# Loading and folding the first MLP bias earlier, with the prologue's warm-up matmuls and the attention times-V schedule rearranged

A Trainium2 kernel in raw Bass, reviewed for correctness before it was run.

## The reference

~~~python
import numpy as np
import jax
import jax.numpy as jnp
def _softmax(x, axis=-1):
    return jax.nn.softmax(x, axis=axis)
def _gelu(x):
    return jax.nn.gelu(x, approximate=True)
def _silu(x):
    return jax.nn.silu(x)
def _sigmoid(x):
    return jax.nn.sigmoid(x)
def _layernorm(x, axis=-1, eps=1e-05):
    m = jnp.mean(x, axis=axis, keepdims=True)
    v = jnp.var(x, axis=axis, keepdims=True)
    return (x - m) / jnp.sqrt(v + eps)
def _scatter_add(tgt, idx, src, axis=0):
    return tgt.at[idx].add(src)
def _segment_sum(src, seg, n):
    return jax.ops.segment_sum(src, seg, n)
kernel_name = 'mk_conv_preact_d2_conv_nchw256_r2_3f93f1'
def setup_inputs(seed: int=0):
    np.random.seed(seed)
    _w = jnp.asarray
    def _rec_inputs():
        import jax
        import jax.numpy as jnp
        _gk = jax.random.key(seed)
        x = -0.0005207 + 1.001 * jax.random.normal(jax.random.fold_in(_gk, 1), (2, 128, 32, 32), jnp.float32)
        return x
    x = _rec_inputs()
    def _L0_conv_setup():
        import jax, jax.numpy as jnp
        import numpy as np
        CHANNELS = 128
        HEADS = 8
        HEAD_DIM = CHANNELS // HEADS
        SCALE = HEAD_DIM ** (-0.5)
        key = jax.random.key(seed)
        ks = jax.random.split(key, 9)
        x = jax.random.normal(ks[0], (2, CHANNELS, 32, 32), dtype=jnp.float32)
        def w(k):
            bound = 1.0 / np.sqrt(HEAD_DIM)
            return jax.random.uniform(k, (HEADS, HEAD_DIM, HEAD_DIM), dtype=jnp.float32, minval=-bound, maxval=bound)
        def b(k):
            bound = 1.0 / np.sqrt(HEAD_DIM)
            return jax.random.uniform(k, (HEADS, HEAD_DIM), dtype=jnp.float32, minval=-bound, maxval=bound)
        return {'x': x, 'Wq': w(ks[1]), 'bq': b(ks[2]), 'Wk': w(ks[3]), 'bk': b(ks[4]), 'Wv': w(ks[5]), 'bv': b(ks[6]), 'Wp': w(ks[7]), 'bp': b(ks[8])}
    _L0_conv_all = _L0_conv_setup()
    _L0_conv_in = {k: v for k, v in _L0_conv_all.items() if k in ('Wq', 'bq', 'Wk', 'bk', 'Wv', 'bv', 'Wp', 'bp')}
    del _L0_conv_all
    def _L1_conv_setup():
        import jax, jax.numpy as jnp
        import numpy as np
        from jax import lax
        B, DIM, H, W = (32, 128, 56, 56)
        HID = 4 * DIM
        EPS = 1e-06
        key = jax.random.key(seed)
        ks = jax.random.split(key, 8)
        x = jax.random.normal(ks[0], (B, DIM, H, W), dtype=jnp.float32)
        conv_w = jax.random.normal(ks[1], (DIM, 1, 7, 7), dtype=jnp.float32) * 0.05
        conv_b = jax.random.normal(ks[2], (DIM,), dtype=jnp.float32) * 0.01
        ln_g = jnp.ones((DIM,), dtype=jnp.float32)
        ln_b = jnp.zeros((DIM,), dtype=jnp.float32)
        w1 = jax.random.normal(ks[3], (DIM, HID), dtype=jnp.float32) * (1.0 / np.sqrt(DIM))
        b1 = jax.random.normal(ks[4], (HID,), dtype=jnp.float32) * 0.01
        w2 = jax.random.normal(ks[5], (HID, DIM), dtype=jnp.float32) * (1.0 / np.sqrt(HID))
        b2 = jax.random.normal(ks[6], (DIM,), dtype=jnp.float32) * 0.01
        return {'x': x, 'conv_w': conv_w, 'conv_b': conv_b, 'ln_g': ln_g, 'ln_b': ln_b, 'w1': w1, 'b1': b1, 'w2': w2, 'b2': b2}
    _L1_conv_all = _L1_conv_setup()
    _L1_conv_in = {k: v for k, v in _L1_conv_all.items() if k in ('conv_w', 'conv_b', 'ln_g', 'ln_b', 'w1', 'b1', 'w2', 'b2')}
    del _L1_conv_all
    return {'x': x, 'L0_conv_Wq': _L0_conv_in['Wq'], 'L0_conv_bq': _L0_conv_in['bq'], 'L0_conv_Wk': _L0_conv_in['Wk'], 'L0_conv_bk': _L0_conv_in['bk'], 'L0_conv_Wv': _L0_conv_in['Wv'], 'L0_conv_bv': _L0_conv_in['bv'], 'L0_conv_Wp': _L0_conv_in['Wp'], 'L0_conv_bp': _L0_conv_in['bp'], 'L1_conv_conv_w': _L1_conv_in['conv_w'], 'L1_conv_conv_b': _L1_conv_in['conv_b'], 'L1_conv_ln_g': _L1_conv_in['ln_g'], 'L1_conv_ln_b': _L1_conv_in['ln_b'], 'L1_conv_w1': _L1_conv_in['w1'], 'L1_conv_b1': _L1_conv_in['b1'], 'L1_conv_w2': _L1_conv_in['w2'], 'L1_conv_b2': _L1_conv_in['b2']}
def reference(x, L0_conv_Wq, L0_conv_bq, L0_conv_Wk, L0_conv_bk, L0_conv_Wv, L0_conv_bv, L0_conv_Wp, L0_conv_bp, L1_conv_conv_w, L1_conv_conv_b, L1_conv_ln_g, L1_conv_ln_b, L1_conv_w1, L1_conv_b1, L1_conv_w2, L1_conv_b2):
    import jax
    import jax.numpy as jnp
    def _L0_conv_ref(x, Wq, bq, Wk, bk, Wv, bv, Wp, bp):
        import jax, jax.numpy as jnp
        import numpy as np
        CHANNELS = 128
        HEADS = 8
        HEAD_DIM = CHANNELS // HEADS
        SCALE = HEAD_DIM ** (-0.5)
        b_, c, h, w = x.shape
        n = h * w
        xh = x.reshape(b_, HEADS, HEAD_DIM, n)
        proj = lambda W, bias, t: jnp.einsum('god,bgdn->bgon', W, t) + bias[None, :, :, None]
        q = proj(Wq, bq, xh)
        k = proj(Wk, bk, xh)
        v = proj(Wv, bv, xh)
        attn = jnp.einsum('bgdi,bgdj->bgij', q, k) * SCALE
        attn = jax.nn.softmax(attn, axis=-1)
        out = jnp.einsum('bgij,bgdj->bgdi', attn, v)
        out = proj(Wp, bp, out)
        return out.reshape(b_, c, h, w)
    def _L1_conv_ref(x, conv_w, conv_b, ln_g, ln_b, w1, b1, w2, b2):
        import jax, jax.numpy as jnp
        import numpy as np
        from jax import lax
        B, DIM, H, W = (32, 128, 56, 56)
        HID = 4 * DIM
        EPS = 1e-06
        dim = x.shape[1]
        y = lax.conv_general_dilated(x, conv_w, window_strides=(1, 1), padding=((3, 3), (3, 3)), dimension_numbers=('NCHW', 'OIHW', 'NCHW'), feature_group_count=dim)
        y = y + conv_b[None, :, None, None]
        y = jnp.transpose(y, (0, 2, 3, 1))
        mu = jnp.mean(y, axis=-1, keepdims=True)
        var = jnp.mean(jnp.square(y - mu), axis=-1, keepdims=True)
        y = (y - mu) * lax.rsqrt(var + EPS) * ln_g + ln_b
        h = jax.nn.gelu(jnp.einsum('bhwc,cf->bhwf', y, w1) + b1, approximate=False)
        y = jnp.einsum('bhwf,fc->bhwc', h, w2) + b2
        return jnp.transpose(y, (0, 3, 1, 2))
    def _gn(v, G=32, eps=1e-05):
        B_, C_, H_, W_ = v.shape
        g = v.reshape(B_, G, C_ // G, H_, W_)
        m = jnp.mean(g, axis=(2, 3, 4), keepdims=True)
        s = jnp.var(g, axis=(2, 3, 4), keepdims=True)
        return ((g - m) / jnp.sqrt(s + eps)).reshape(v.shape)
    def _ln_c(v, eps=1e-06):
        m = jnp.mean(v, axis=1, keepdims=True)
        s = jnp.var(v, axis=1, keepdims=True)
        return (v - m) / jnp.sqrt(s + eps)
    def _ln_t(v, eps=1e-05):
        m = jnp.mean(v, axis=-1, keepdims=True)
        s = jnp.var(v, axis=-1, keepdims=True)
        return (v - m) / jnp.sqrt(s + eps)
    def _to_tokens(v):
        B_, C_, H_, W_ = v.shape
        return v.reshape(B_, C_, H_ * W_).transpose(0, 2, 1)
    def _from_tokens(t, like):
        B_, C_, H_, W_ = like.shape
        return t.transpose(0, 2, 1).reshape(B_, C_, H_, W_)
    x = x + _L0_conv_ref(_gn(x), L0_conv_Wq, L0_conv_bq, L0_conv_Wk, L0_conv_bk, L0_conv_Wv, L0_conv_bv, L0_conv_Wp, L0_conv_bp)
    x = x + _L1_conv_ref(_gn(x), L1_conv_conv_w, L1_conv_conv_b, L1_conv_ln_g, L1_conv_ln_b, L1_conv_w1, L1_conv_b1, L1_conv_w2, L1_conv_b2)
    return x
_drawn_inputs = setup_inputs
def setup_inputs(seed=0):
    import zlib
    import numpy as np
    out = dict(_drawn_inputs(seed))
    spreads = {'L1_conv_ln_g': (1.0, 0.2), 'L1_conv_ln_b': (0.0, 0.1)}
    factors = {'L0_conv_bq': 8.0,
     'L0_conv_bk': 8.0,
     'L1_conv_conv_b': 3.369,
     'L1_conv_b1': 8.0,
     'L1_conv_b2': 6.578}
    for name, (base, spread) in spreads.items():
        noise = np.random.default_rng([zlib.crc32(name.encode()), seed]).standard_normal(out[name].shape)
        drawn = base * np.exp(spread * noise) if base else spread * noise
        out[name] = jnp.asarray(drawn.astype(out[name].dtype))
    for name, factor in factors.items():
        out[name] = (out[name] * factor).astype(out[name].dtype)
    return out
~~~

## The kernel before

This version passed the check below.

Parts that the change does not touch are left out, as marked.

~~~python
from contextlib import ExitStack
import concourse.bass as bass
from concourse import mybir
F32 = mybir.dt.float32
BF16 = mybir.dt.bfloat16
F32R = mybir.dt.float32r
ACT = mybir.ActivationFunctionType
ALU = mybir.AluOpType
AX = mybir.AxisListType
P = 128
B = 2
HEADS, D = 8, 16
SIDE = 32
N = SIDE * SIDE
T = B * HEADS
NT = N // P
HALF = N // 2
PARTS = 2
TERMS = 3
STACK = TERMS * D
ROWS = STACK + PARTS
GROUP_ROWS = 64
CELLS = 3
Q_ORDER = (0, 0, 1)
K_ORDER = (0, 1, 0)
SCALE = float(D) ** -0.5
VW = 32
PR = 4
KS = 7
PAD = KS // 2
WIDE = SIDE + 2 * PAD
PADDED = WIDE * WIDE
SHIFTS = 4
CG = P // SHIFTS
GROUPS = P // CG
SPAN = 2
TAPS = GROUPS * KS * SPAN
HID = 4 * P
FC = HID // P
PE_RUNS = (7, 10)
DVE_TAPS = (12, 14)
PE_TAPS = tuple(n // SPAN * KS + n % SPAN * SHIFTS for n in PE_RUNS)
PE_ROWS = tuple(-(-n // SPAN) for n in PE_RUNS)
POOL_TAPS = KS * KS - PE_TAPS[0] - DVE_TAPS[0]
PIECES = ((0, 0, N), (1, 0, HALF), (1, HALF, N))
OUTPUTS = PIECES[:-1] + ((1, HALF, HALF + N // 4), (1, HALF + N // 4, N))
SPLIT = tuple(max(SIDE // 2, SIDE // 2 + n - 1 - PAD) for n in PE_ROWS)
TOP = tuple(n + PAD for n in SPLIT)
GN_EPS = 1e-5
LN_EPS = 1e-6
(C_GROUP, C_WQ, C_WK) = range(0, 3 * P, P)
(V_BQ, V_BK, V_BP, V_CB, V_G, V_B, V_B2, V_B1) = range(3 * P, 3 * P + 8)
C_SOON = V_B1 + FC
(C_WV, C_WP, C_ID, C_CENTRE, C_MEAN, C_ONES, C_MASK) = range(C_SOON, C_SOON + 7 * P, P)
C_TAPS = C_MASK + CG
C_CONV = C_TAPS + TAPS
C_END = C_CONV + KS * KS
SUMS_INSIDE = 2 * (2 * KS - 2)
AHEAD = 2 * NT - 3
LATER = 2
UT_AT = 128
GN_AT = 384
TURN_AT = 4
BANKS = (4, 5, 7)
FINISH = {(HEADS, 6): ("oc", 0), (HEADS + 1, 0): ("oc", 1), (HEADS + 1, 2): ("proj", 0), (HEADS + 1, 6): ("proj", 1),
# ... lines 66 to 82 left out
def build(nc, x, wpack, bvrow, ones3, w1, w2, out):
    pad_dram = nc.dram_tensor("pad_dram", (P, PADDED + SHIFTS), F32, kind="Internal").ap()
# ... lines 85 to 87 left out
    with ExitStack() as ctx:
        def sb(name, shape, dt=F32):
            return ctx.enter_context(nc.sbuf_tensor(name, shape, dt))
        def sem(name):
            return ctx.enter_context(nc.semaphore(name))
# ... lines 93 to 134 left out
        ps = ctx.enter_context(nc.psum_tensor("ps", [P, 8, HALF], F32))
# ... lines 136 to 179 left out
        ones = w[:, C_ONES:C_ONES + P]
        def vec(c, n=1):
            return w[:, c:c + n]
        def image(tile):
# ... lines 184 to 215 left out
        def gn_half(v, n, c, source, *arrived):
            v.wait_ge(*arrived)
            nc.vector.bn_stats(gn_tiles[n][0][:, 6 * c:6 * c + 6],
                               source[:, c * HALF:(c + 1) * HALF]).then_inc(S("gn_stats"), 1)
        def gn_aggregate(v, n):
            v.wait_ge(S("gn_stats"), 2 * n + 2)
            nc.vector.bn_aggr(gn_tiles[n][1][:, :], gn_tiles[n][0][:, :]).then_inc(S("gn_chan"), 1)
        def gn_spread(v, n):
            _, chan, dev, spread, _, _, mean = gn_tiles[n]
            v.wait_ge(S("gn_mean"), n + 1)
            v.wait_ge(S("gn_chan"), n + 1)
            nc.vector.tensor_copy(mean[:, :], gn_out(n, 0)).then_inc(S("gn_mean2"), 1)
            v.wait_ge(S("gn_mean2"), n + 1)
            nc.vector.tensor_tensor(dev[:, :], chan[:, 0:1], mean[:, :], ALU.subtract).then_inc(S("gn_dev"), 1)
            v.wait_ge(S("gn_dev"), n + 1)
            nc.vector.scalar_tensor_tensor(out=spread[:, :], in0=dev[:, :], scalar=dev[:, 0:1], in1=chan[:, 1:2],
                                           op0=ALU.mult, op1=ALU.add).then_inc(S("gn_spread"), 1)
        def gn_vareps(v, n):
            v.wait_ge(S("gn_var"), n + 1)
            nc.vector.tensor_scalar(gn_tiles[n][4][:, :], gn_out(n, 1), GN_EPS, None, ALU.add)\
                .then_inc(S("gn_ve"), 1)
        def gn_shift(v, n):
            rs, mean = gn_tiles[n][5:7]
            v.wait_ge(S("gn_rstd"), n + 1)
            nc.vector.tensor_scalar(nshift[:, n - B:n - B + 1], mean[:, 0:1], rs[:, 0:1], -1.0, ALU.mult, ALU.mult)\
                .then_inc(S("gn_shift"), 1)
        def gn_apply(v, n, source, dest, done):
            rs, mean = gn_tiles[n][5:7]
            v.wait_ge(S("gn_rstd"), n + 1)
            nc.vector.tensor_scalar(dest, source, mean[:, 0:1], rs[:, 0:1],
                                    ALU.subtract, ALU.mult).then_inc(done, 1)
        def gn_pe_mean(t, n):
# ... lines 248 to 275 left out
            for half in range(2):
                queue.wait_ge(S(f"conv{half}", 0), 1)
            for s in shifts:
                for g in range(GROUPS):
                    queue.dma_start(xr[s * CG:(s + 1) * CG, g, lo:hi], xpad[g * CG:(g + 1) * CG, lo + s:hi + s])\
                        .then_inc(S(f"rep{h}", 1), 16)
        @block.sync
        def _(sp):
            for c in range(2):
                cols = slice(c * HALF, (c + 1) * HALF)
                sp.dma_start(xs[:, 0, cols], x[0][:, cols]).then_inc(S(f"x_half{c}"), 16)
            sp.dma_start(w[:, 0:C_SOON], wpack[:, 0:C_SOON]).then_inc(S("w_soon"), 16)
            sp.dma_start(xs[:, 1, :], x[1]).then_inc(S("x_1"), 16)
            sp.dma_start(w[:, C_SOON:C_END], wpack[:, C_SOON:C_END]).then_inc(S("w"), 16)
            sp.dma_start(bv[:, :], bvrow.rearrange("a p -> p a")).then_inc(S("bv"), 16)
            for n in range(PARTS):
                stack(sp, 0, 0, n)
            stack(sp, 1, 0, 0, (2,))
            stack(sp, 1, 0, 1)
            for i in range(2):
                for n in range(PARTS):
                    stack(sp, i, 1, n)
            sp.dma_start(w1s[:, :], w1).then_inc(S("w12"), 16)
            sp.dma_start(w2s[:, :, :], w2.rearrange("(f p) c -> p f c", p=P)).then_inc(S("w12"), 16)
            sp.wait_ge(S("minus"), 1)
            for r in range(2):
                sp.dma_start(
                    ks[r * GROUP_ROWS + STACK:r * GROUP_ROWS + ROWS, :].bitcast(F32).rearrange("p (a n) -> p a n", n=N),
                    minus[:, :].rearrange("p (a n) -> p a n", a=1).broadcast_to([PARTS, CELLS, N]))\
                    .then_inc(S("kones"), 16)
            for t in range(2, 4):
                for n in range(PARTS):
                    stack(sp, 0, t, n)
                    stack(sp, 1, t, n)
            def row_max(s):
                sp.wait_ge(mt_done, s + 1)
                sp.dma_start(qs[rows_of(s) + STACK:rows_of(s) + ROWS, cell_of(s):cell_of(s) + N].bitcast(F32)
                             .rearrange("r (i p) -> r i p", p=P),
                             mrows[:, s % 2, :].bitcast(F32)).then_inc(s_mrow[s % 2], 16)
            def next_stack(t):
                if t not in (2, 3, 4, 6):
                    sp.wait_ge(st_ready, 2 * NT * (last_in_cell(t) + 1))
                for n in range(PARTS):
                    stack(sp, 0, t, n)
                    stack(sp, 1, t, n)
            def send_pad(b, h):
                lo, hi = ends(b, h)
                sp.wait_ge(S("xpad", b), h + 1)
                sp.dma_start(pad_dram[:, lo + h * (SHIFTS - 1):hi + SHIFTS - 1],
                             xpad[:, lo + h * (SHIFTS - 1):hi + SHIFTS - 1]).then_inc(S(f"pad_sent{h}", b), 16)
            def fill(b, h):
                lo, hi = ends(b, h)
                sp.wait_ge(S(f"pad_sent{h}", b), 16)
                for s in range(SHIFTS):
                    sp.dma_start(xr[s * CG:(s + 1) * CG, :, lo:hi],
                                 pad_dram[:, lo + s:hi + s].rearrange("(g c) n -> c g n", c=CG))\
                        .then_inc(S(f"rep{h}", b), 16)
            row_max(0)
            for t in range(1, T):
# ... lines 335 to 342 left out
                elif t == T - 3:
                    fill(0, 1)
            fill_directly(sp, 0, range(SHIFTS))
            fill_directly(sp, 1, range(SHIFTS // 2))
            for k, (b, lo, hi) in enumerate(OUTPUTS):
                sp.wait_ge(S("fin"), k + 1)
                sp.dma_start(out[b][:, lo:hi], fin[b][:, lo:hi]).then_inc(S("out"), 16)
            sp.wait_ge(S("out"), 16 * len(OUTPUTS))
        @block.gpsimd
        def _(g):
# ... lines 353 to 371 left out
                nc.gpsimd.tensor_tensor(low, mx[:, r, :], high, ALU.subtract).then_inc(m_step, 1)
            def low_part(i):
                g.wait_ge(S(f"part{i}0", 1), 1)
                g.wait_ge(S(f"copied{i}"), 1)
                nc.gpsimd.tensor_tensor(hl[:, 1, i, 1, :], hl[:, 1, i, 1, :].bitcast(F32), hl[:, 1, i, 0, :].bitcast(F32),
                                        ALU.subtract).then_inc(S(f"part{i}1", 1), 1)
            split_max(0)
            for i in range(2):
                low_part(i)
            split_max(1)
            nc.gpsimd.memset(xpad[:, :], 0.0).then_inc(S("xpad0"), 1)
            nc.gpsimd.tensor_tensor(
                wt[:, :, :], w[:, C_TAPS:C_CONV].rearrange("p (m a) -> p m a", a=1).broadcast_to([P, TAPS, CG]),
                w[:, C_MASK:C_MASK + CG].rearrange("p (a c) -> p a c", a=1).broadcast_to([P, TAPS, CG]),
                ALU.mult).then_inc(S("wt"), 1)
            g.wait_ge(S("w12"), 32)
            nc.gpsimd.tensor_scalar(w1g[:, :], w1s[:, :], vec(V_G), 0.0, ALU.mult, ALU.add).then_inc(S("w1g"), 1)
            def added(out, a, b):
                n = steps[0]
                if n:
                    g.wait_ge(S("inside"), n)
                else:
                    g.wait_ge(S("w"), 16)
                if b is None:
                    nc.gpsimd.tensor_scalar(out, a, 1.0, 0.0, ALU.mult, ALU.add).then_inc(S("inside"), 1)
                else:
                    nc.gpsimd.tensor_tensor(out, a, b, ALU.add).then_inc(S("inside"), 1)
                steps[0] += 1
            def sums_inside(line, tap, spread, middle):
                added(line(0), tap(PAD), tap(PAD + 1))
                for d in range(PAD + 2, KS):
# ... lines 403 to 420 left out
            def pad_image():
                g.wait_ge(S("xpad0"), 1)
                g.wait_ge(S("projected"), 2)
                nc.gpsimd.tensor_tensor(inner, image(xs[:, 0, :]), image(oc[:, 0, :]), ALU.add).then_inc(S("xpad", 0), 2)
                g.wait_ge(S("xpad", 0), 2)
                nc.gpsimd.tensor_copy(image(x1[:, 0, :]), inner).then_inc(S("x1", 0), 1)
            def conv_taps(lo, hi):
                for k in range(lo, hi):
                    tap = PE_TAPS[0] + DVE_TAPS[0] + k
                    if k == 0:
                        g.wait_ge(S("xpad", 0), 2)
                        nc.gpsimd.tensor_scalar(image(acc_pool), window(0, tap), weight(tap), 0.0, ALU.mult, ALU.add)\
                            .then_inc(S("pool_tap"), 1)
                    else:
                        g.wait_ge(S("pool_tap"), k)
                        nc.gpsimd.tensor_scalar(image(product), window(0, tap), weight(tap), 0.0, ALU.mult, ALU.add)\
                            .then_inc(S("pool_product"), 1)
                        g.wait_ge(S("pool_product"), k)
                        nc.gpsimd.tensor_tensor(acc_pool, acc_pool, product, ALU.add).then_inc(S("pool_tap"), 1)
            def ln_pow(k):
                g.wait_ge(S("ln_ve"), k + 1)
# ... lines 442 to 466 left out
        def _(a):
# ... lines 468 to 527 left out
            def copy_oc(c):
                a.wait_ge(S("ot_T", 0), c + 1)
                nc.scalar.activation(oc[:, 0, c * HALF:(c + 1) * HALF], bank("oc", c), ACT.Copy).then_inc(S("oc", 0), 1)
            def copy_proj(c):
                a.wait_ge(S("bout"), 1)
# ... lines 533 to 552 left out
            for t in range(T):
                head(t, also.get(t, {}))
            def gelus(k, first=0, end=FC):
                b, lo, hi = PIECES[k]
                for f in range(first, end):
                    a.wait_ge(S("hid"), FC * k + f + 1)
                    a.wait_ge(S("b1"), 1)
                    nc.scalar.activation(hid[b][:, f, lo:hi], sm[f % 2][:, lo:hi], ACT.Gelu,
                                         bias=b1s[:, f:f + 1]).then_inc(S("gelu"), 1)
            copy_u(T - 1)
            ln_centred(0)
            a.wait_ge(S("ot_T", 1), 1)
            nc.scalar.activation(oc[:, 1, 0:HALF], lower[:, 0:HALF], ACT.Copy).then_inc(S("oc", 1), 1)
            gelus(0)
            a.wait_ge(S("rep0", 1), 16 * SHIFTS * GROUPS)
# ... lines 568 to 575 left out
            gelus(2)
        @block.vector
        def _(v):
            def low_part(i, c):
                v.wait_ge(S(f"part{i}0", 0), c + 1)
                cols = slice(c * HALF, (c + 1) * HALF)
                nc.vector.scalar_tensor_tensor(out=hl[:, 0, i, 1, cols], in0=sm[i][:, cols], scalar=vec(V_BQ + i),
                                               in1=hl[:, 0, i, 0, cols].bitcast(F32), op0=ALU.add, op1=ALU.subtract)\
                    .then_inc(S(f"part{i}1", 0), 1)
            for c in range(2):
# ... lines 586 to 589 left out
            gn_apply(v, 0, xs[:, 0, :], xn[:, 0, :], S("xn", 0))
            for c in range(2):
                gn_half(v, 1, c, xs[:, 1, :], S("x_1"), 16)
            gn_aggregate(v, 1)
            v.wait_ge(S("w_soon"), 16)
            low_part(0, 0)
            gn_spread(v, 1)
            low_part(0, 1)
            low_part(1, 0)
            gn_vareps(v, 1)
            low_part(1, 1)
            gn_apply(v, 1, xs[:, 1, :], xn[:, 1, :], S("xn", 1))
            v.wait_ge(S("value_bias"), 1)
            nc.vector.tensor_tensor(bout[:, :], mi[:, GN_AT + 4 * B:GN_AT + 4 * B + 1], vec(V_BP), ALU.add)\
                .then_inc(S("bout"), 1)
            def maxima(s, i):
                v.wait_ge(s_ready, NT * s + (i + 1))
                if i == 0 and s >= 2:
                    v.wait_ge(m_step, 2 * s - 2)
                nc.vector.tensor_reduce(mx[:, s % 2, i:i + 1], sm[(NT * s + i) % 2], AX.X, ALU.max).then_inc(max_done, 1)
            def normalise(t):
                r = t % 2
                if t < T - 2:
                    v.wait_ge(us_ready, t + 1)
                else:
                    v.wait_ge(ot_ready, t + 1)
                nc.vector.reciprocal(rden[:, r, :, :], otp_of(t)[:, :, :, D]).then_inc(rd_ready, 1)
                v.wait_ge(rd_ready, t + 1)
                nc.vector.tensor_tensor(
                    ot[:, :, t * D:(t + 1) * D].rearrange("p (q k) d -> p q k d", k=2),
                    otp_of(t)[:, :, :, 0:D],
                    rden[:, r, :, :].rearrange("p q (k a) -> p q k a", a=1).broadcast_to([P, 4, 2, D]), ALU.mult).then_inc(ot_done, 1)
            def head(t, also={}):
                for j in range(NT):
                    maxima(*divmod(NT * t + j + AHEAD, NT))
                    if j == TURN_AT and t:
                        normalise(t - 1)
                    if j in also:
                        also[j]()
            def conv_taps(k, lo, hi=None):
# ... lines 630 to 632 left out
                for n in range(lo, DVE_TAPS[b] if hi is None else min(hi, DVE_TAPS[b])):
                    tap = PE_TAPS[b] + n
                    if n == 0:
                        v.wait_ge(S("xpad", b), 2)
                        if b == 0:
                            v.wait_ge(S("stack", T - 1), 16 * 2 * TERMS)
                        nc.vector.tensor_scalar(sums, window(k, tap), weight(tap), 0.0, ALU.mult, ALU.add)\
                            .then_inc(S("dve_tap", b), 1)
                    else:
                        v.wait_ge(S("dve_tap", b), before + n)
                        nc.vector.scalar_tensor_tensor(out=sums, in0=window(k, tap), scalar=weight(tap), in1=sums,
                                                       op0=ALU.mult, op1=ALU.add).then_inc(S("dve_tap", b), 1)
            def conv_sum(k):
                b, lo, hi = PIECES[k]
                rs = gn_tiles[B + b][5][:, 0:1]
                v.wait_ge(S("dve_tap", b), DVE_TAPS[b] * (k - b + 1))
                if b == 0:
                    v.wait_ge(S("pool_tap"), POOL_TAPS)
                    nc.vector.tensor_tensor(acc[0], acc[0], acc_pool, ALU.add).then_inc(S("acc"), 1)
                    v.wait_ge(S("acc"), 1)
                v.wait_ge(S("border"), b + 1)
                nc.vector.scalar_tensor_tensor(out=acc[b][:, lo:hi], in0=acc[b][:, lo:hi], scalar=rs, in1=diag[:, lo:hi],
                                               op0=ALU.mult, op1=ALU.add).then_inc(S("scaled"), 1)
                v.wait_ge(S("scaled"), k + 1)
                v.wait_ge(S(f"conv{lo // HALF}", b), 1)
                v.wait_ge(S(f"conv{hi // HALF - 1}", b), 1)
                nc.vector.scalar_tensor_tensor(out=y[b][:, lo:hi], in0=conv_out[:, lo:hi], scalar=rs, in1=acc[b][:, lo:hi],
                                               op0=ALU.mult, op1=ALU.add).then_inc(S("y"), 1)
            def ln_copy(k):
                v.wait_ge(S("ln_var"), k + 1)
                nc.vector.tensor_copy(variance[:, k, 0:quarter(k)], var_out(k)).then_inc(S("ln_row"), 1)
            def ln_eps(k):
                v.wait_ge(S("ln_turned"), k + 1)
                nc.vector.tensor_scalar(vareps[:, k, 0:tiles(k)], var_turned(k), LN_EPS, None, ALU.add)\
                    .then_inc(S("ln_ve"), 1)
            def ln_diag(k):
                v.wait_ge(S("ln_rstd"), k + 1)
                if k:
                    v.wait_ge(S("scale"), k)
                nc.vector.tensor_tensor(
                    diag[:, 0:tiles(k) * P].rearrange("p (i c) -> p i c", c=P),
                    ident.rearrange("p (a c) -> p a c", a=1).broadcast_to([P, tiles(k), P]),
                    rstd[:, k, 0:tiles(k)].rearrange("p (i a) -> p i a", a=1).broadcast_to([P, tiles(k), P]), ALU.mult)\
                    .then_inc(S("diag"), 1)
            def ln_apply(k):
                b, lo, hi = PIECES[k]
                v.wait_ge(S("scale"), k + 1)
                v.wait_ge(S("yc"), k + 1)
                nc.vector.tensor_tensor(yn[:, b, lo:hi], yc[b][:, lo:hi], scale_out(k)[:, 0:hi - lo], ALU.mult)\
                    .then_inc(S("yn"), 1)
            def output(k):
                for b, lo, hi in OUTPUTS[k:] if k == len(PIECES) - 1 else OUTPUTS[k:k + 1]:
                    v.wait_ge(S("mlp"), k + 1)
                    nc.vector.scalar_tensor_tensor(out=image(fin[b][:, lo:hi]), in0=image(mlp_out[:, lo:hi]),
                                                   scalar=vec(V_B2), in1=x1_rows(b, lo, hi),
                                                   op0=ALU.add, op1=ALU.add).then_inc(S("fin"), 1)
            def residual_padded(c):
                lo, hi = (0, SPLIT[1] * SIDE) if c == 0 else (SPLIT[1] * SIDE, N)
                if c == 0:
                    v.wait_ge(S("pool_tap"), POOL_TAPS)
                    v.wait_ge(S("dve_tap", 0), DVE_TAPS[0])
                    for h in range(2):
                        v.wait_ge(S(f"pad_sent{h}", 0), 16)
                    v.wait_ge(S("projp", 1), 2)
                nc.vector.scalar_tensor_tensor(out=inner[:, lo // SIDE:hi // SIDE, :], in0=image(lower[:, lo:hi]),
                                               scalar=bout[:, 0:1], in1=image(xs[:, 1, lo:hi]),
                                               op0=ALU.add, op1=ALU.add).then_inc(S("xpad", 1), 1)
            for k in range(AHEAD):
                maxima(*divmod(k, NT))
                if k == 6:
                    v.wait_ge(S("lnb"), 1)
                    nc.vector.tensor_tensor(b1s[:, :], lnb, vec(V_B1, FC), ALU.add).then_inc(S("b1"), 1)
            for t in range(T - 2):
                head(t)
            for k in range(NT * (T - 2) + AHEAD, NT * T):
                maxima(*divmod(k, NT))
            for c in range(2):
                gn_half(v, B, c, x1[:, 0, :], S("x1", 0), 1)
            gn_aggregate(v, B)
            conv_taps(0, 0, 2)
            normalise(T - 3)
            conv_taps(0, 2, 4)
            gn_spread(v, B)
            conv_taps(0, 4, 5)
            conv_taps(0, 5, 8)
            gn_vareps(v, B)
            conv_taps(0, 8, 10)
# ... lines 720 to 728 left out
            v.wait_ge(S("ot_T", 1), 2)
            nc.vector.tensor_copy(oc[:, 1, HALF:N], lower[:, HALF:N]).then_inc(S("oc_low"), 1)
            for c in range(2):
                residual_padded(c)
            for c in range(2):
                v.wait_ge(S("xpad", 1), 2)
                nc.vector.bn_stats(gn_tiles[B + 1][0][:, 6 * c:6 * c + 6],
                                   inner[:, c * SIDE // 2:(c + 1) * SIDE // 2, :]).then_inc(S("gn_stats"), 1)
            gn_aggregate(v, B + 1)
# ... lines 738 to 764 left out
        def _(t_):
            def project(b, i, lo=0, hi=2):
# ... lines 767 to 769 left out
                for c in range(lo, hi):
                    last = nc.tensor.matmul(projected[b][i][:, c * HALF:(c + 1) * HALF], vec(C_WQ + i * P, P),
                                            xn[:, b, c * HALF:(c + 1) * HALF], start=True, stop=True)
                    last.then_inc(S(f"proj{i}", b), 1)
            def project_v(b, lo, hi):
                t_.wait_ge(S("w"), 16)
                if b:
                    t_.wait_ge(S("copied1"), 1)
                for j in range(lo, hi):
                    o = st[j // 4][:, (j % 4) * P:(j % 4 + 1) * P]
                    last = nc.tensor.matmul(o, xn[:, b, j * P:(j + 1) * P], vec(C_WV, P), start=True, stop=True)
                if hi == NT:
                    last.then_inc(S("projv", b), 1)
            def value_bias():
                t_.wait_ge(S("bv"), 16)
                t_.wait_ge(S("w"), 16)
                t_.wait_ge(S("gn_ve"), B)
                nc.tensor.matmul(mi[:, GN_AT + 4 * B:GN_AT + 4 * B + 1], vec(C_WP, P), bv[:, :], start=True, stop=True)\
                    .then_inc(S("value_bias"), 1)
            def first_bias():
                t_.wait_ge(S("w12"), 32)
                for f in range(FC):
                    last = nc.tensor.matmul(lnb[:, f:f + 1], w1s[:, f * P:(f + 1) * P], vec(V_B), start=True, stop=True)
                last.then_inc(S("lnb"), 1)
            def keep_busy(n, where=pv):
                for _ in range(n):
                    nc.tensor.matmul(where, warm[:, 0:P], warm[:, :], start=True, stop=True)
            t_.wait_ge(S("warm"), 1)
            keep_busy(11)
            t_.wait_ge(S("w_soon"), 16)
            gn_pe_mean(t_, 0)
            keep_busy(2)
            gn_pe_var(t_, 0)
            keep_busy(5)
            project(0, 0)
            gn_pe_mean(t_, 1)
            project(0, 1)
            gn_pe_var(t_, 1)
            project_v(0, 0, NT)
            value_bias()
            project(1, 0)
            def scores(k, c):
                s, i = divmod(k, NT)
                if c == 0:
                    if k >= 2:
                        t_.wait_ge(max_done, k - 1)
                    if i == 0:
                        t_.wait_ge(S("stack", s), 16 * 2 * TERMS)
                rows = slice(rows_of(s), rows_of(s) + STACK)
                last = nc.tensor.matmul(sm[k % 2][:, c * HALF:(c + 1) * HALF],
                                        qs[rows, cell_of(s) + i * P:cell_of(s) + (i + 1) * P],
                                        ks[rows, cell_of(s) + c * HALF:cell_of(s) + (c + 1) * HALF],
                                        start=True, stop=True)
                if c == 1:
                    last.then_inc(s_ready, 1)
            def free(*use):
                if use not in previous:
                    return
                kind, *of = previous[use]
# ... lines 829 to 853 left out
            def scores_t(n, c):
                t, j = divmod(n, NT)
                free("half", n, c)
                if j == 0 and c == 0:
                    t_.wait_ge(s_mrow[t % 2], 16 * (t // 2 + 1))
                rows = slice(rows_of(t), rows_of(t) + ROWS)
                nc.tensor.matmul(bank("half", n, c), ks[rows, cell_of(t) + j * P:cell_of(t) + (j + 1) * P],
                                 qs[rows, cell_of(t) + c * HALF:cell_of(t) + (c + 1) * HALF],
                                 start=True, stop=True).then_inc(st_ready, 1)
            def times_v(n):
                t, j = divmod(n, NT)
                if j == 0 and t:
                    t_.wait_ge(u_ready, t)
                t_.wait_ge(exp_done, 2 * n + 2)
# ... lines 868 to 872 left out
            def both_scores(n):
                for c in range(2):
                    scores_t(n, c)
                    if n + AHEAD < NT * T:
                        scores(n + AHEAD, c)
            def head(t, also=()):
                for j in range(NT):
                    n = NT * t + j
                    both_scores(n)
                    if j == TURN_AT:
                        free("turn", t)
                        if t:
                            turn_u(t - 1)
                        if t + 1 < T:
                            turn_max(t + 1)
                    if n < 2:
                        keep_busy(3)
                    if (t, j) in FINISH:
                        finish(*FINISH[t, j])
                    if j % 2 == 0 and n:
                        times_v(n - 2)
                        times_v(n - 1)
                    for at, function, *arguments in also:
                        if at == j:
                            function(*arguments)
            def finish(kind, *of):
                free(kind, *of)
                if kind == "oc":
                    t_.wait_ge(ot_done, HEADS)
                    for i in range(NT // 2):
                        last = nc.tensor.transpose(bank("oc", *of)[:, i * P:(i + 1) * P], ot[:, of[0] * NT // 2 + i, 0:P], ident)
                    last.then_inc(S("ot_T", 0), 1)
                elif kind == "proj":
                    t_.wait_ge(S("oc", 0), of[0] + 1)
                    nc.tensor.matmul(bank("proj", *of), vec(C_WP, P), oc[:, 0, of[0] * HALF:(of[0] + 1) * HALF],
                                     start=True, stop=True).then_inc(S("projp", 0), 1)
                elif kind == "mean":
                    gn_pe_mean(t_, B)
                elif kind == "var":
                    gn_pe_var(t_, B)
            for i in range(2):
                t_.wait_ge(S(f"part{i}1", 0), 2)
            keep_busy(4, sm[0][:, 0:HALF])
            for k in range(AHEAD):
                for c in range(2):
                    scores(k, c)
                if k in (1, 3):
                    project(1, 1, k // 2, k // 2 + 1)
                if k == 4:
                    t_.wait_ge(S("copied0"), 1)
                if k == 5:
                    first_bias()
                if k in (7, 9):
                    project_v(1, 2 * (k - 7), 2 * (k - 5))
                if k == 9:
                    t_.wait_ge(S("b1"), 1)
                    turn_max(0)
                if k in (4, 6, 8, 10, 11, 12):
                    keep_busy(1 + k // 10)
            t_.wait_ge(S("kones"), 32)
            t_.wait_ge(S("va", 1), 1)
            for t in range(T - 2):
                head(t)
            def conv(b, half, lo, hi):
                if lo == 0:
                    t_.wait_ge(S(f"rep{half}", b), 16 * SHIFTS * (GROUPS if b else 1))
                    if b == 0:
                        t_.wait_ge(S("wt"), 1)
                        t_.wait_ge(max_done, NT * T - 1)
                for m in range(lo, hi):
                    dy, e = m // SPAN, m % SPAN
                    at = (dy + half * SIDE // 2) * WIDE + e * SHIFTS
                    for g in range(GROUPS):
                        rows = xr[:, g, at:at + SIDE // 2 * WIDE].rearrange("p (a c) -> p a c", c=WIDE)
                        last = nc.tensor.matmul(conv_out[g * CG:(g + 1) * CG, half * HALF:(half + 1) * HALF],
                                                wt[:, g * KS * SPAN + m, :], rows[:, :, 0:SIDE],
                                                start=(m == 0), stop=(m == PE_RUNS[b] - 1))
                if hi == PE_RUNS[b]:
                    last.then_inc(S(f"conv{half}", b), 1)
            def banks(k):
                _, lo, hi = PIECES[k]
                return [slice(c, c + HALF) for c in range(lo, hi, HALF)]
            def centre_out(k):
                b = PIECES[k][0]
                t_.wait_ge(S("y"), k + 1)
                t_.wait_ge(S("b1"), 1)
                for cols in banks(k):
                    last = nc.tensor.matmul(centred[:, cols], centre, y[b][:, cols], start=True, stop=True)
# ... lines 961 to 978 left out
            def ln_scale(k):
# ... lines 980 to 982 left out
                for c in range(len(banks(k))):
                    last = nc.tensor.matmul(scale_out(k)[:, c * HALF:(c + 1) * HALF], ones,
                                            diag[:, c * HALF:(c + 1) * HALF], start=True, stop=True)
                last.then_inc(S("scale"), 1)
            def mlp(k, f, c=None):
                b = PIECES[k][0]
                if f == 0:
                    t_.wait_ge(S("yn"), k + 1)
                    t_.wait_ge(S("w1g"), 1)
                elif f >= 2:
                    t_.wait_ge(S("gelu"), FC * k + f - 1)
                for n, cols in enumerate(banks(k)):
                    if c is None or c == n:
                        last = nc.tensor.matmul(sm[f % 2][:, cols], w1g[:, f * P:(f + 1) * P],
                                                yn[:, b, cols], start=True, stop=True)
                if c != 0:
                    last.then_inc(S("hid"), 1)
            def mlp_down(k, f):
                b = PIECES[k][0]
                t_.wait_ge(S("gelu"), FC * k + f + 1)
                if f == 0:
                    if k:
                        t_.wait_ge(S("fin"), 1)
                    else:
                        t_.wait_ge(S("xpad", 1), 2)
                for cols in banks(k):
                    last = nc.tensor.matmul(mlp_out[:, cols], w2s[:, f, :], hid[b][:, f, cols],
                                            start=(f == 0), stop=(f == FC - 1), skip_group_check=True)
                if f == FC - 1:
                    last.then_inc(S("mlp"), 1)
            units = PE_RUNS[0]
            quads = [(conv, 0, n // units, n % units, n % units + 1) for n in range(2 * units)]
            head(T - 2, [(3 + n * 5 // (2 * units), *quads[n]) for n in range(2 * units)])
            head(T - 1, [(3, centre_out, 0), (5, ln_var, 0), (6, ln_turn, 0)])
            times_v(NT * T - 2)
            times_v(NT * T - 1)
            turn_u(T - 1)
            ln_scale(0)
# ... lines 1021 to 1025 left out
            for c, done in enumerate((S("oc", 1), S("oc_low"))):
                t_.wait_ge(done, 1)
                nc.tensor.matmul(lower[:, c * HALF:(c + 1) * HALF], vec(C_WP, P), oc[:, 1, c * HALF:(c + 1) * HALF],
                                 start=True, stop=True).then_inc(S("projp", 1), 1)
            for f in range(FC):
                mlp(0, f)
            gn_pe_mean(t_, B + 1)
            mlp_down(0, 0)
            mlp_down(0, 1)
            gn_pe_var(t_, B + 1)
            for f in range(2, FC):
                mlp_down(0, f)
            units = PE_RUNS[1]
# ... lines 1039 to 1053 left out
            ln_turn(2)
            for f in range(0, FC - 1):
                mlp_down(1, f)
            ln_scale(2)
            for f in range(FC - 1, FC):
                mlp_down(1, f)
            mlp(2, 0)
            mlp(2, 1)
            for f in range(2, FC):
                mlp(2, f)
                mlp_down(2, f - 2)
# ... lines 1065 to 1067 left out
def kernel(**inputs):
# ... lines 1069 to 1082 left out
    mask = np.tile(np.eye(CG, dtype=f32), (SHIFTS, 1))
# ... lines 1084 to 1105 left out
    args = [nc.dram_tensor(n, a.shape, mybir.dt.from_np(a.dtype), kind="ExternalInput").ap()
            for n, a in arrays.items()]
    out = nc.dram_tensor("out", (B, P, N), F32, kind="ExternalOutput").ap()
# ... lines 1109 to 1112 left out
~~~

## The change

The change moves the LN-bias fold (w1ᵀ·ln_b + b1) out of the score look-ahead loop and into the prologue, directly after the value-bias product. For that, w1 is loaded earlier on the sync queue, and w1 and w2 each get their own semaphore. The times-V matmuls now run one per step, two steps behind the scores, instead of in pairs on even steps. Filler matmuls are redistributed so that the tensor engine stays busy through the start.

~~~diff
--- before.py
+++ after.py
@@ -287,17 +287,17 @@
             sp.dma_start(w[:, 0:C_SOON], wpack[:, 0:C_SOON]).then_inc(S("w_soon"), 16)
             sp.dma_start(xs[:, 1, :], x[1]).then_inc(S("x_1"), 16)
             sp.dma_start(w[:, C_SOON:C_END], wpack[:, C_SOON:C_END]).then_inc(S("w"), 16)
             sp.dma_start(bv[:, :], bvrow.rearrange("a p -> p a")).then_inc(S("bv"), 16)
+            sp.dma_start(w1s[:, :], w1).then_inc(S("w1"), 16)
             for n in range(PARTS):
                 stack(sp, 0, 0, n)
             stack(sp, 1, 0, 0, (2,))
             stack(sp, 1, 0, 1)
             for i in range(2):
                 for n in range(PARTS):
                     stack(sp, i, 1, n)
-            sp.dma_start(w1s[:, :], w1).then_inc(S("w12"), 16)
-            sp.dma_start(w2s[:, :, :], w2.rearrange("(f p) c -> p f c", p=P)).then_inc(S("w12"), 16)
+            sp.dma_start(w2s[:, :, :], w2.rearrange("(f p) c -> p f c", p=P)).then_inc(S("w2"), 16)
             sp.wait_ge(S("minus"), 1)
             for r in range(2):
                 sp.dma_start(
                     ks[r * GROUP_ROWS + STACK:r * GROUP_ROWS + ROWS, :].bitcast(F32).rearrange("p (a n) -> p a n", n=N),
@@ -383,9 +383,9 @@
             nc.gpsimd.tensor_tensor(
                 wt[:, :, :], w[:, C_TAPS:C_CONV].rearrange("p (m a) -> p m a", a=1).broadcast_to([P, TAPS, CG]),
                 w[:, C_MASK:C_MASK + CG].rearrange("p (a c) -> p a c", a=1).broadcast_to([P, TAPS, CG]),
                 ALU.mult).then_inc(S("wt"), 1)
-            g.wait_ge(S("w12"), 32)
+            g.wait_ge(S("w1"), 16)
             nc.gpsimd.tensor_scalar(w1g[:, :], w1s[:, :], vec(V_G), 0.0, ALU.mult, ALU.add).then_inc(S("w1g"), 1)
             def added(out, a, b):
                 n = steps[0]
                 if n:
@@ -601,8 +601,10 @@
             gn_apply(v, 1, xs[:, 1, :], xn[:, 1, :], S("xn", 1))
             v.wait_ge(S("value_bias"), 1)
             nc.vector.tensor_tensor(bout[:, :], mi[:, GN_AT + 4 * B:GN_AT + 4 * B + 1], vec(V_BP), ALU.add)\
                 .then_inc(S("bout"), 1)
+            v.wait_ge(S("lnb"), 1)
+            nc.vector.tensor_tensor(b1s[:, :], lnb, vec(V_B1, FC), ALU.add).then_inc(S("b1"), 1)
             def maxima(s, i):
                 v.wait_ge(s_ready, NT * s + (i + 1))
                 if i == 0 and s >= 2:
                     v.wait_ge(m_step, 2 * s - 2)
@@ -698,11 +700,8 @@
                                                scalar=bout[:, 0:1], in1=image(xs[:, 1, lo:hi]),
                                                op0=ALU.add, op1=ALU.add).then_inc(S("xpad", 1), 1)
             for k in range(AHEAD):
                 maxima(*divmod(k, NT))
-                if k == 6:
-                    v.wait_ge(S("lnb"), 1)
-                    nc.vector.tensor_tensor(b1s[:, :], lnb, vec(V_B1, FC), ALU.add).then_inc(S("b1"), 1)
             for t in range(T - 2):
                 head(t)
             for k in range(NT * (T - 2) + AHEAD, NT * T):
                 maxima(*divmod(k, NT))
@@ -786,9 +785,9 @@
                 t_.wait_ge(S("gn_ve"), B)
                 nc.tensor.matmul(mi[:, GN_AT + 4 * B:GN_AT + 4 * B + 1], vec(C_WP, P), bv[:, :], start=True, stop=True)\
                     .then_inc(S("value_bias"), 1)
             def first_bias():
-                t_.wait_ge(S("w12"), 32)
+                t_.wait_ge(S("w1"), 16)
                 for f in range(FC):
                     last = nc.tensor.matmul(lnb[:, f:f + 1], w1s[:, f * P:(f + 1) * P], vec(V_B), start=True, stop=True)
                 last.then_inc(S("lnb"), 1)
             def keep_busy(n, where=pv):
@@ -806,8 +805,10 @@
             project(0, 1)
             gn_pe_var(t_, 1)
             project_v(0, 0, NT)
             value_bias()
+            first_bias()
+            t_.wait_ge(S("b1"), 1)
             project(1, 0)
             def scores(k, c):
                 s, i = divmod(k, NT)
                 if c == 0:
@@ -884,15 +885,14 @@
                         if t:
                             turn_u(t - 1)
                         if t + 1 < T:
                             turn_max(t + 1)
-                    if n < 2:
-                        keep_busy(3)
+                    if n < LATER:
+                        keep_busy(2)
                     if (t, j) in FINISH:
                         finish(*FINISH[t, j])
-                    if j % 2 == 0 and n:
-                        times_v(n - 2)
-                        times_v(n - 1)
+                    if n >= LATER:
+                        times_v(n - LATER)
                     for at, function, *arguments in also:
                         if at == j:
                             function(*arguments)
             def finish(kind, *of):
@@ -911,25 +911,24 @@
                 elif kind == "var":
                     gn_pe_var(t_, B)
             for i in range(2):
                 t_.wait_ge(S(f"part{i}1", 0), 2)
-            keep_busy(4, sm[0][:, 0:HALF])
+            keep_busy(3, sm[0][:, 0:HALF])
             for k in range(AHEAD):
                 for c in range(2):
                     scores(k, c)
                 if k in (1, 3):
                     project(1, 1, k // 2, k // 2 + 1)
+                if k == 2:
+                    keep_busy(1, st[1])
                 if k == 4:
                     t_.wait_ge(S("copied0"), 1)
-                if k == 5:
-                    first_bias()
                 if k in (7, 9):
                     project_v(1, 2 * (k - 7), 2 * (k - 5))
                 if k == 9:
-                    t_.wait_ge(S("b1"), 1)
                     turn_max(0)
-                if k in (4, 6, 8, 10, 11, 12):
-                    keep_busy(1 + k // 10)
+                if k >= 4 and k not in (7, 9):
+                    keep_busy(2)
             t_.wait_ge(S("kones"), 32)
             t_.wait_ge(S("va", 1), 1)
             for t in range(T - 2):
                 head(t)
@@ -1000,8 +999,9 @@
             def mlp_down(k, f):
                 b = PIECES[k][0]
                 t_.wait_ge(S("gelu"), FC * k + f + 1)
                 if f == 0:
+                    t_.wait_ge(S("w2"), 16)
                     if k:
                         t_.wait_ge(S("fin"), 1)
                     else:
                         t_.wait_ge(S("xpad", 1), 2)
~~~

## The check

The check is the build for the chip, then a run in the instruction-level simulator with its race detector on. The run must end, and the outputs must be finite and agree with the reference within bounds. The ways it can end:

A. it passes
B. a data race: two accesses to the same memory (SBUF, PSUM or DRAM) that nothing orders, a PSUM bank conflict among them
C. a semaphore race: a wait that different increments can meet, or an increment or clear that is not ordered with a wait and can change what the wait sees
D. deadlock or hang: instructions wait on each other for ever, whether the build finds the cycle, the simulator stops, or the run times out
E. NaN or inf turns up in an output or on the way
F. wrong values: finite, but they differ from the reference by more than the check allows
G. a read of memory that was never written or still holds another tile's data, or an access out of bounds
H. the build refuses the kernel: no space, an operand or instruction that the hardware rules do not allow, or a check of the builder such as low-precision accumulation
I. the chip stops the program with an error

## The review, before the run

**Semaphores w1 and w2.** `w12` carried two DMAs and every user waited for 32. Now `w1` gets one +16, and `first_bias` and the `w1g` product wait for 16. `w2` gets one +16, and `mlp_down` waits for it at `f == 0`. No visible user of `w12` remains. Names such as `S(f"rep{h}", b)` suggest semaphores made on demand, and a semaphore `out` already coexists with the DRAM tensor `out`. Safe.

**Deadlock in the prologue.** The tensor engine now stops at `t_.wait_ge(S("b1"), 1)` before `project(1, 0)`. On Vector, `b1s` follows `low_part`, `gn_apply(1)` and `bout`. These need only loads, earlier tensor work, the `part{i}0` signals that `low_part` waits for, and the rstd. The w1 DMA now sits before the `stack` calls, so it waits on none of them. No cycle.

**times_v.** The order is still 0, 1, 2, …. The last head ends with `times_v(NT*T-3)`, and the two trailing calls finish the set. Only odd indices move, from step m+1 to m+2. U of head t-1 is complete at j=1, before `turn_u` at j=4. `times_v` for j=0 still waits `u_ready`. With three rotating banks, `scores_t(NT*t+1, 1)` needs about the exp of (NT*t, 0). That deadlocks only if Scalar copies U before that exp, which is unlikely but hidden.

**Fillers into pv.** At `k >= 4` they come after `copied0`. In `head` they run at n < 2, before the first `times_v(0)`. Safe.

**Filler into st[1] at k == 2.** It comes before `project(1, 1, 1, 2)` refills that bank at k=3. The old V of batch 0 must already be copied. `project(1, 1, 0, 1)` at k=1 presumably waits for that in its hidden lines. Small doubt.

**Where lnb lives.** `sm` takes four banks, `st` two and `pv` one.
- `mi` is in none of these. `keep_busy(5)`, `project` and `project_v(0, …)` would otherwise overwrite group-norm results still unread.
- So `mi` is in the eighth bank.
- In the old code `lnb` was written at k=5 and read after maximum 6. `pv` was overwritten at k=6 and `st[0]` at k=7 without waiting for that read. `st[1]` still held batch 1's projection, and `sm` held scores.
- By elimination `lnb` is in `mi`'s bank. The new `b1` wait before `project(1, 0)` agrees with this.

**value_bias, bout, first_bias.** The tensor engine writes `mi[:, GN_AT + 4*B]` and raises `value_bias`. Vector then reads that column into `bout`. The tensor engine continues into `first_bias`, whose only wait is `t_.wait_ge(S("w1"), 16)`, a DMA semaphore. Its four matmuls write `lnb` in the bank Vector is reading.
- Nothing orders these matmuls against the `bout` read. `lnb` orders only the later `b1s` read, and the `b1` wait comes after the writes.
- Before the change, `first_bias` came after `scores(5, 0)`, which waits for `max_done >= 4`. Those maxima follow `bout` in Vector's program, so the pair was ordered.
- The columns differ, but the Trainium skill's PSUM page says a TensorE write and a VectorE access to one bank and quadrant collide even at disjoint columns, and asks for guarding by bank.
- The code itself observes this rule: `value_bias` waits `S("gn_ve") >= B`, although the variance Vector reads there is in another column.
- A wait on `S("bout") >= 1` before the matmuls would close it.

In time, Vector probably reaches `bout` after the short matmuls, since `low_part(1, 1)` and `gn_apply(1)` come first. A check that looks only at overlap might miss it. One that uses ordering would not.

**Numerics and reads.** The formulas are unchanged. `vec(V_B)` and `vec(V_B1, FC)` lie below `C_SOON` and are covered by `w_soon`.

Least trust: `first_bias()` directly after `value_bias()`, with no wait on `bout`.

Chances: A 26%, B 61%, C 2%, D 5%, E 1%, F 2%, G 1%, H 1%, I 1%.

Forecast: B.

## The result

The version failed with a data race.

~~~text
PsumBankConflict: PSUM bank conflict (core 0): DVE READ(ps) and the earlier PE WRITE(ps) both use PSUM bank 7, partitions 0-31, and nothing orders them: the earlier instruction is PE instruction #39 and engine DVE is only synchronized with PE instructions through #35. Two engines may not access one 2048-byte PSUM bank within the same 32-partition quadrant at the same time, reads included and whether or not their bytes overlap (here partitions 0-127 on PE and 0-127 on DVE): the bank is one single-ported RAM per partition and the hardware does not arbitrate. On trn2 the NEFF runs to completion and NRT reports TRAINIUM_NC_ERROR_TYPE_PSUM_COLLISION (NRT_EXEC_COMPLETED_WITH_ERR, code 1004), a colliding read can return corrupted data and a colliding Activation or DVE write is mostly dropped; measured for every pairing of a PE write, an Activation read or write and a DVE read or write in one block, clean across quadrants and across banks. Order the two with a semaphore wait, or put them on different banks. (neuron-cc's scheduler fences such pairs, in a pass concourse does not run; Tile serializes the accesses to each PSUM bank.)
Prior Instruction I-2021 :  PE Matmult out=[dt.float32@ps_set+3980:[[4096, 128], [1, 1]]] in=[dt.float32@w_set+389:[[1300, 128], [1, 1]], dt.float32@w1s_set+384:[[512, 128], [1, 128]]] start_tensor_calc=True stop_tensor_calc=True tile_size=(128, 128) tile_position=(0, 0)  update:S[lnb]++1
Current Instruction I-1446 : DVE TensorTensor wait:S[value_bias]>=1 out=[dt.float32@bout_set:[[1, 128], [1, 1]]] in=[dt.float32@ps_set+3976:[[4096, 128], [1, 1]], dt.float32@w_set+386:[[1300, 128], [1, 1]]] op=AluOpType.add  update:S[bout]++1
~~~

## The repair

A later version passed the same check. Against the failing version:

~~~diff
--- before.py
+++ after.py
@@ -781,38 +781,39 @@
                     last.then_inc(S("projv", b), 1)
             def value_bias():
                 t_.wait_ge(S("bv"), 16)
                 t_.wait_ge(S("w"), 16)
                 t_.wait_ge(S("gn_ve"), B)
                 nc.tensor.matmul(mi[:, GN_AT + 4 * B:GN_AT + 4 * B + 1], vec(C_WP, P), bv[:, :], start=True, stop=True)\
                     .then_inc(S("value_bias"), 1)
             def first_bias():
                 t_.wait_ge(S("w1"), 16)
+                t_.wait_ge(S("gn_ve"), B)
                 for f in range(FC):
                     last = nc.tensor.matmul(lnb[:, f:f + 1], w1s[:, f * P:(f + 1) * P], vec(V_B), start=True, stop=True)
                 last.then_inc(S("lnb"), 1)
             def keep_busy(n, where=pv):
                 for _ in range(n):
                     nc.tensor.matmul(where, warm[:, 0:P], warm[:, :], start=True, stop=True)
             t_.wait_ge(S("warm"), 1)
             keep_busy(11)
             t_.wait_ge(S("w_soon"), 16)
             gn_pe_mean(t_, 0)
             keep_busy(2)
             gn_pe_var(t_, 0)
             keep_busy(5)
             project(0, 0)
             gn_pe_mean(t_, 1)
             project(0, 1)
             gn_pe_var(t_, 1)
             project_v(0, 0, NT)
+            first_bias()
             value_bias()
-            first_bias()
             t_.wait_ge(S("b1"), 1)
             project(1, 0)
             def scores(k, c):
                 s, i = divmod(k, NT)
                 if c == 0:
                     if k >= 2:
                         t_.wait_ge(max_done, k - 1)
                     if i == 0:
                         t_.wait_ge(S("stack", s), 16 * 2 * TERMS)
~~~

## Which parts matter

Each of these was run through the same check:

- only the part of the repair at lines 790 to 790 (from `for f in range(FC):`) of the failing version: failed with a data race, as before
- only the part of the repair at lines 808 to 809 (from `value_bias()`) of the failing version: failed with a data race, as before

## Why

**The bank.** The message's offsets show who shares it. The read of `ps` at 3976 is column 392 of bank 7 (3976 − 7·512), which is `GN_AT + 4 * B` = 384 + 8. The write at 3980 is column 396. Its weights start at `w1s` + 384, so it is the `f` = 3 matmul of `first_bias`. The four columns of `lnb` are therefore 393 to 396 of the same bank.

**The order in the failing version.** The tensor engine runs `value_bias()` and then `first_bias()`.
- The matmul of `value_bias` raises `value_bias`, and Vector waits for that before it reads column 392 into `bout`.
- The four `first_bias` matmuls that follow wait only for `t_.wait_ge(S("w1"), 16)`, a load's semaphore.
- Nothing makes them wait for the `bout` read. Nothing makes that read wait for them either: `v.wait_ge(S("lnb"), 1)` comes after it in Vector's program, just ahead of the `b1s` read. `t_.wait_ge(S("b1"), 1)` comes after the writes.

The tool's numbers fit. Vector is synchronized "through #35", and the conflicting write is #39, four matmuls later. The printed matmuls up to and including `value_bias` add up to 35 if each group-norm helper issues one and numbering starts at 1. The helpers' bodies are left out, so this count is a consistency check, not proof.

**Why the version before passed.** `first_bias` ran at `k == 5`, after `scores(5, 0)`, which waits for `max_done` ≥ 4. Those maxima follow `bout` in Vector's program, so the read was already finished. Moving `first_bias` removed that ordering without replacing it.

**The repair.** It has two parts, and the runs show that neither passes alone.
- The swap puts `first_bias()` before `value_bias()`. TensorE matmuls complete in program order, so `value_bias` now rises after all four `lnb` writes. The wait that Vector already had covers them. The later `b1` wait holds back the writes that follow.
- `t_.wait_ge(S("gn_ve"), B)` in `first_bias` is needed because the swap moves these writes ahead of the same wait inside `value_bias`. Without it nothing visible holds them behind the `gn_vareps(v, 1)` read of the batch-1 variance. That read is by inference in the same bank: `value_bias` guards its own write with `gn_ve`.

The wait alone fails because in the old order `value_bias` had already waited for `gn_ve`, so it adds nothing. The swap alone also failed with a data race, but its message is not shown. That the second conflict is the variance read is an inference from the code.

Together the two parts order the accesses with semaphores. This cures the fault and does not merely silence the check. After the repair the `gn_ve` wait inside `value_bias` looks redundant (not run). A wait on `S("bout")` ≥ 1 before `first_bias` in the failing order would also order the pair by reading (not run).

The rest of the change (the split of `w12`, the new times-V order, the moved fillers) is unchanged in the repaired version, which passed, so it is not part of this fault.

## On a chip

It could do harm. The Trainium skill's PSUM page states that a TensorE write and a VectorE read in one bank and quadrant at the same time raise a collision error (status 1004) and can corrupt the read, even at different columns. Nothing shown says that the two would overlap in time on a chip: the tool calls the write the earlier access, and Vector may regularly come late enough.

## The review in hindsight

The review named the pair, the bank and the missing order, and its forecast was right. Two steps decided it. First, it placed `lnb` in the bank of `mi` by elimination, from what the old code kept in, or wrote to, every other bank. Second, it asked what the four matmuls wait for and found only `t_.wait_ge(S("w1"), 16)`, while `lnb` "orders only the later `b1s` read, and the `b1` wait comes after the writes".

It also found the ordering that the move had lost, through `max_done` at `scores(5, 0)`. It took the `gn_ve` wait in `value_bias` as a sign that the code guards this bank across columns. The repair puts that same wait into `first_bias`.

It did not let timing close the suspicion, although it expected Vector to arrive after the matmuls. The tool's "earlier PE WRITE" agrees with that expectation, and the check failed all the same. The fix it proposed, a wait on `bout`, is not the one used and was not run.

## What to carry to other kernels

When a PSUM producer moves to an earlier place, list every other engine's access to that whole bank, at other columns too, and find the wait that now orders each one against it. A wait on one matmul's semaphore covers the matmuls before it in the tensor engine's order, not those after it. So when two small results share a bank, check that the semaphore that the reader waits for rises after the last of their writes, or that each of their writes after it waits for the reader, that these writes wait for earlier reads of the bank, and that later writes to the bank wait for the reader. When a swap moves a write ahead of a wait, carry the wait along: here the swap without the wait, and the wait without the swap, both still raced.
